# A change to a kernel

A Trainium2 kernel in Tile for eight cores. Each change is traced through the code before it is run; then its result is given, and at the end why.

## The reference

~~~python
import numpy as np
import jax
import jax.numpy as jnp
def _softmax(x, axis=-1):
    return jax.nn.softmax(x, axis=axis)
def _gelu(x):
    return jax.nn.gelu(x, approximate=True)
def _silu(x):
    return jax.nn.silu(x)
def _sigmoid(x):
    return jax.nn.sigmoid(x)
def _layernorm(x, axis=-1, eps=1e-05):
    m = jnp.mean(x, axis=axis, keepdims=True)
    v = jnp.var(x, axis=axis, keepdims=True)
    return (x - m) / jnp.sqrt(v + eps)
def _scatter_add(tgt, idx, src, axis=0):
    return tgt.at[idx].add(src)
def _segment_sum(src, seg, n):
    return jax.ops.segment_sum(src, seg, n)
kernel_name = 'mk_recurrent_d1_jaxref_r2_e02a45'
def setup_float32(seed: int=0):
    np.random.seed(seed)
    _w = jnp.asarray
    def _L0_attn_setup():
        import jax, jax.numpy as jnp
        import numpy as np
        TTT_LR = 0.01
        LN_EPS = 1e-05
        key = jax.random.key(0)
        ks = jax.random.split(key, 4)
        B, S, D, DS = (4, 1024, 512, 64)
        sc = 1.0 / np.sqrt(D).astype(np.float32)
        return {'x': jax.random.normal(ks[0], (B, S, D), dtype=jnp.float32), 'Wk': jax.random.normal(ks[1], (DS, D), dtype=jnp.float32) * sc, 'bk': jnp.zeros((DS,), jnp.float32), 'Wv': jax.random.normal(ks[2], (D, D), dtype=jnp.float32) * sc, 'bv': jnp.zeros((D,), jnp.float32), 'Wq': jax.random.normal(ks[3], (DS, D), dtype=jnp.float32) * sc, 'bq': jnp.zeros((DS,), jnp.float32), 'gamma': jnp.ones((D,), jnp.float32), 'beta': jnp.zeros((D,), jnp.float32)}
    _L0_attn_in = _L0_attn_setup()
    def _L0_ffn_setup():
        import jax, jax.numpy as jnp
        import numpy as np
        DIM = 512
        def _reference_tuple_inner(x, W_r, W_k, W_v, mu_r, mu_k):
            B, T, C = x.shape
            x_prev = jnp.concatenate([jnp.zeros((B, 1, C), x.dtype), x[:, :-1, :]], axis=1)
            xr = mu_r * x + (1.0 - mu_r) * x_prev
            xk = mu_k * x + (1.0 - mu_k) * x_prev
            r = jax.nn.sigmoid(jnp.einsum('btc,dc->btd', xr, W_r))
            k = jnp.einsum('btc,dc->btd', xk, W_k)
            k_act = jnp.square(jax.nn.relu(k))
            out = r * jnp.einsum('btc,dc->btd', k_act, W_v)
            new_state = x[:, -1, :]
            return (out, new_state)
        key = jax.random.key(0)
        ks = jax.random.split(key, 6)
        B, T, C = (8, 1024, DIM)
        x = jax.random.normal(ks[0], (B, T, C), dtype=jnp.float32)
        s = 1.0 / np.sqrt(C)
        W_r = jax.random.uniform(ks[1], (C, C), jnp.float32, -s, s)
        W_k = jax.random.uniform(ks[2], (C, C), jnp.float32, -s, s)
        W_v = jax.random.uniform(ks[3], (C, C), jnp.float32, -s, s)
        mu_r = jax.random.uniform(ks[4], (C,), jnp.float32)
        mu_k = jax.random.uniform(ks[5], (C,), jnp.float32)
        return {'x': x, 'W_r': W_r, 'W_k': W_k, 'W_v': W_v, 'mu_r': mu_r, 'mu_k': mu_k}
    _L0_ffn_in = _L0_ffn_setup()
    _d = {'L0_attn_x': _L0_attn_in['x'], 'L0_attn_Wk': _L0_attn_in['Wk'], 'L0_attn_bk': _L0_attn_in['bk'], 'L0_attn_Wv': _L0_attn_in['Wv'], 'L0_attn_bv': _L0_attn_in['bv'], 'L0_attn_Wq': _L0_attn_in['Wq'], 'L0_attn_bq': _L0_attn_in['bq'], 'L0_attn_gamma': _L0_attn_in['gamma'], 'L0_attn_beta': _L0_attn_in['beta'], 'L0_ffn_W_r': _L0_ffn_in['W_r'], 'L0_ffn_W_k': _L0_ffn_in['W_k'], 'L0_ffn_W_v': _L0_ffn_in['W_v'], 'L0_ffn_mu_r': _L0_ffn_in['mu_r'], 'L0_ffn_mu_k': _L0_ffn_in['mu_k']}
    _x0 = _d['L0_attn_x']
    _d['L0_attn_x'] = jax.random.normal(jax.random.fold_in(jax.random.key(0), 1), (2, 4096, 512), dtype=_x0.dtype)
    del _x0
    return _d
def reference_float32(L0_attn_x, L0_attn_Wk, L0_attn_bk, L0_attn_Wv, L0_attn_bv, L0_attn_Wq, L0_attn_bq, L0_attn_gamma, L0_attn_beta, L0_ffn_W_r, L0_ffn_W_k, L0_ffn_W_v, L0_ffn_mu_r, L0_ffn_mu_k):
    def _L0_attn_ref(x, Wk, bk, Wv, bv, Wq, bq, gamma, beta):
        import jax, jax.numpy as jnp
        import numpy as np
        TTT_LR = 0.01
        LN_EPS = 1e-05
        B, S, D = x.shape
        DS = Wk.shape[0]
        mu = jnp.mean(x, axis=-1, keepdims=True)
        var = jnp.mean((x - mu) ** 2, axis=-1, keepdims=True)
        h = (x - mu) * jax.lax.rsqrt(var + LN_EPS) * gamma + beta
        keys = jnp.einsum('bsd,ed->bse', h, Wk) + bk
        values = jnp.einsum('bsd,ed->bse', h, Wv) + bv
        queries = jnp.einsum('bsd,ed->bse', h, Wq) + bq
        def step(W, qkv):
            q_t, k_t, v_t = qkv
            y_t = jnp.einsum('bds,bs->bd', W, q_t)
            pred = jnp.einsum('bds,bs->bd', W, k_t)
            err = pred - v_t
            W = W - TTT_LR * err[:, :, None] * k_t[:, None, :]
            return (W, y_t)
        W0 = jnp.zeros((B, D, DS), x.dtype)
        qs = jnp.swapaxes(queries, 0, 1)
        ks_ = jnp.swapaxes(keys, 0, 1)
        vs = jnp.swapaxes(values, 0, 1)
        _, ys = jax.lax.scan(step, W0, (qs, ks_, vs))
        y = jnp.swapaxes(ys, 0, 1)
        return x + y
    def _L0_ffn_ref(x, W_r, W_k, W_v, mu_r, mu_k):
        import jax, jax.numpy as jnp
        import numpy as np
        DIM = 512
        def _reference_tuple_inner(x, W_r, W_k, W_v, mu_r, mu_k):
            B, T, C = x.shape
            x_prev = jnp.concatenate([jnp.zeros((B, 1, C), x.dtype), x[:, :-1, :]], axis=1)
            xr = mu_r * x + (1.0 - mu_r) * x_prev
            xk = mu_k * x + (1.0 - mu_k) * x_prev
            r = jax.nn.sigmoid(jnp.einsum('btc,dc->btd', xr, W_r))
            k = jnp.einsum('btc,dc->btd', xk, W_k)
            k_act = jnp.square(jax.nn.relu(k))
            out = r * jnp.einsum('btc,dc->btd', k_act, W_v)
            new_state = x[:, -1, :]
            return (out, new_state)
        return _reference_tuple_inner(x, W_r, W_k, W_v, mu_r, mu_k)[0]
    x = L0_attn_x
    xn = _layernorm(x, axis=-1)
    s = _L0_attn_ref(xn, L0_attn_Wk, L0_attn_bk, L0_attn_Wv, L0_attn_bv, L0_attn_Wq, L0_attn_bq, L0_attn_gamma, L0_attn_beta)
    g = _silu(_L0_ffn_ref(xn, L0_ffn_W_r, L0_ffn_W_k, L0_ffn_W_v, L0_ffn_mu_r, L0_ffn_mu_k))
    x = x + s * g
    return x
_drawn_inputs = setup_float32
def setup_float32(seed=0):
    import zlib
    import numpy as np
    out = dict(_drawn_inputs(seed))
    spreads = {'L0_attn_bk': (0.0, 0.1),
     'L0_attn_bv': (0.0, 0.8),
     'L0_attn_bq': (0.0, 0.465),
     'L0_attn_gamma': (1.0, 0.2),
     'L0_attn_beta': (0.0, 0.1)}
    factors = {'L0_ffn_mu_r': 2.817}
    for name, (base, spread) in spreads.items():
        noise = np.random.default_rng([zlib.crc32(name.encode()), seed]).standard_normal(out[name].shape)
        drawn = base * np.exp(spread * noise) if base else spread * noise
        out[name] = jnp.asarray(drawn.astype(out[name].dtype))
    for name, factor in factors.items():
        out[name] = (out[name] * factor).astype(out[name].dtype)
    return out
def setup_inputs():
    return {k: jnp.asarray(v).astype(jnp.bfloat16) for k, v in setup_float32(0).items()}
def reference(**inputs):
    out = reference_float32(**{k: v.astype(jnp.float32) for k, v in inputs.items()})
    return jax.tree.map(lambda v: v.astype(jnp.bfloat16), out)
~~~

## The kernel

This version passes the check below. Lines that stand in the diff are not repeated here, as marked.

~~~python
# ... lines 1 to 3 stand in the diff
from concourse.kernels.custom_comms.operand import get_peer_info
GROUPS = [list(range(8))]
ALU = mybir.AluOpType
ACT = mybir.ActivationFunctionType
BF = mybir.dt.bfloat16
F32 = mybir.dt.float32
LR = 0.01
# ... lines 11 to 35 stand in the diff
        for r in range(8):
            t[k, r] = (r // 4 == k // 4) and (r % 4 < k % 4)
        t[k, 8] = k % 4 != 0
    return t
def kernel(tc, ins, outs):
    nc = tc.nc
    x, out = ins["L0_attn_x"], outs[0]
    V, S, P, T = nc.vector, nc.scalar, nc.gpsimd, nc.tensor
    xf = x[:, :, :].flatten_outer_dims()
# ... lines 45 to 133 stand in the diff
            V.bn_aggr(mv[:, i, :], bs[:])
            if i % 2:
# ... lines 136 to 294 stand in the diff
        xnh = wk.tile([1, 512], BF, name="xnh")
        flag = wk.tile([1, 1], BF, name="flag")
# ... lines 297 to 302 stand in the diff
        ph = big()
# ... lines 304 to 324 stand in the diff
                pk = big()
                for cb in range(4):
                    T.matmul(pk[:], wkT[:, cb, 128 * d:128 * d + 128], xk[:, cb, hs], start=cb == 0, stop=cb == 3)
# ... lines 328 to 364 stand in the diff
~~~

## The check

Each version is built for the chip and then run in the instruction-level simulator with its race detector on. The run must end, and the outputs must be finite and agree with the reference within bounds. A version can fail by a data race, a semaphore race, a deadlock, NaN or inf, wrong values, a read of memory that it has not written, or a refusal by the build. The simulator fills memory that was never written with NaN and refuses most reads of bytes that still belong to an earlier tile. Tile gives a tile its slot at its first write; tiles of one tag take their slots in the order in which the code first writes them, while other ready work may be reordered; a deadlock over slots is found when the kernel is built. The race detector takes semaphore waits and drains, with what follows from them, as order. Queue order serves between TensorE's matmuls and transposes, except in the row-tile case below; on another engine it does not order a compute instruction's write after an earlier compute instruction's read, whatever the distance. It also counts as data races, when nothing orders them, two engines on one PSUM bank and 32-partition quadrant, reads included; two matmuls from different row tiles of one tiling mode into one bank and quadrant; and two Pool instructions in which different Q7 cores both read or both write the same 16 partitions, the cores being counted from each operand's start partition. A wait on an engine's compute instruction covers its earlier compute instructions. Most reads of SBUF or PSUM bytes last written under another tensor's name are refused, padding included.

## Change 1, to the kernel above

~~~diff
--- before.py
+++ after.py
@@ -1,3 +1,5 @@
+from contextlib import ExitStack
+import ml_dtypes
 import numpy as np
 from concourse import mybir, bass
 from concourse.libnrt import ArmIdentity, logical_to_physical_core_id
@@ -11,25 +13,31 @@
 EPS = 1e-5
 NT = 8
 def input_shard_spec():
-    return {}
+    c8 = ("core_a", "core_b", "hbm")
+    return {
+        "L0_attn_Wv": (c8, None),
+        "L0_attn_bv": (c8,),
+        "L0_ffn_W_k": (c8, None),
+        "L0_ffn_W_r": (c8, None),
+        "L0_ffn_W_v": (c8, None),
+    }
 def core(arm, r):
     base = arm.logical - arm.logical % 8
     return ArmIdentity(logical_to_physical_core_id(base + r, arm.node_id_4), n=128).pa
 def const_table():
-    t = np.zeros((128, 128 + 256 + 5 * 64 + 128), np.float32)
+    t = np.zeros((128, 832), np.float32)
     i = np.arange(128)[:, None]
     j = np.arange(128)[None, :]
     t[:, 0:128] = i == j
     t[:, 128:256] = i < j
-    t[:, 256:384] = i < j
     r = np.arange(128)[:, None] % 64
     c = np.arange(64)[None, :]
-    for l in range(1, 6):
+    t[:, 256:320] = r == c
+    for l in range(6):
         b = 1 << l
-        t[:, 384 + 64 * (l - 1):384 + 64 * l] = -1.0 * ((r // (2 * b) == c // (2 * b)) & (r // b % 2 == 1) & (c // b % 2 == 0))
-    t[:, 704:768] = -1.0 * ((r // 2 == c // 2) & (r % 2 == 1) & (c % 2 == 0))
-    t[:, 768:832] = -1.0 * ((r // 2 == c // 2) & (r % 2 == 0) & (c % 2 == 1))
-    return t
+        t[:, 320 + 64 * l:384 + 64 * l] = -1.0 * ((r // (2 * b) == c // (2 * b)) & (r // b % 2 == 1) & (c // b % 2 == 0))
+    t[:, 704:768] = -1.0 * ((r // 2 == c // 2) & (r % 2 == 0) & (c % 2 == 1))
+    return t.astype(ml_dtypes.bfloat16)
 def core_table():
     t = np.zeros((8, 16), np.float32)
     for k in range(8):
@@ -45,89 +53,206 @@
     of = out[:, :, :].flatten_outer_dims()
     ctab = nc.inline_tensor(const_table(), name="ctab")
     ktab = nc.inline_tensor(core_table(), name="ktab")
-    from contextlib import ExitStack
+    lo, hi = slice(0, 64), slice(64, 128)
     with ExitStack() as st:
         cp = st.enter_context(tc.sbuf_pool(name="cp", bufs=1))
         wk = st.enter_context(tc.sbuf_pool(name="wk", bufs=2))
         ps = st.enter_context(tc.psum_pool(name="ps", bufs=1))
-        def big(name="pw"):
-            return ps.tile([128, 512], F32, name=name, tag="pw", bufs=3)
-        def dps(name="pd"):
-            return ps.tile([128, 512], F32, name=name, tag="pd", bufs=3)
-        def tps(name="pt"):
-            return ps.tile([128, 1024], BF, name=name, tag="pt", bufs=2)
+        def big():
+            return ps.tile([128, 512], F32, name="pw", tag="pw", bufs=3)
+        def dps():
+            return ps.tile([128, 512], F32, name="pd", tag="pd", bufs=3)
+        def tps():
+            return ps.tile([128, 1024], BF, name="pt", tag="pt", bufs=2)
+        def sb(name, shape, dt=BF, tag=None):
+            return cp.tile(shape, dt, name=name, tag=tag or name)
+        wvx = sb("wvx", [128, 8, 384])
+        wx = sb("wx", [128, 8, 768])
+        ev = sb("ev", [128, 8, 576])
+        every = [sb(f"every{i}", [128, 7, 512]) for i in range(NT)]
+        cc = st.enter_context(tc.collective(replica_groups=GROUPS, shared_outs=[wvx[:], wx[:], ev[:]] + [e[:] for e in every], sems=3 + NT))
         pid = nc.sync.partition_id()
-        wkq = cp.tile([128, 512], BF, name="wkq")
-        nc.scalar.dma_start(out=wkq[0:64, :], in_=ins["L0_attn_Wk"][:, :])
-        nc.scalar.dma_start(out=wkq[64:128, :], in_=ins["L0_attn_Wq"][:, :])
-        ct = cp.tile([128, 832], F32, name="ct")
-        nc.scalar.dma_start(out=ct[:], in_=ctab[:, :])
-        par = cp.tile([16, 128], BF, name="par")
-        for k, n in enumerate(["L0_attn_gamma", "L0_attn_beta", "L0_ffn_mu_r", "L0_ffn_mu_k"]):
-            nc.scalar.dma_start(out=par[4 * k:4 * k + 4, :], in_=ins[n][:].rearrange("(a b) -> a b", a=4))
-        brow = cp.tile([1, 640], BF, name="brow")
-        nc.scalar.dma_start(out=brow[:, 0:64], in_=ins["L0_attn_bk"][:].unsqueeze(0))
-        nc.scalar.dma_start(out=brow[:, 64:128], in_=ins["L0_attn_bq"][:].unsqueeze(0))
-        nc.scalar.dma_start(out=brow[:, 128:640], in_=ins["L0_attn_bv"][:].unsqueeze(0))
-        xt = cp.tile([128, NT, 512], BF, name="xt")
+        xt = sb("xt", [128, NT, 512])
         for i in range(0, NT, 2):
             nc.sync.dma_start(out=xt[:, i:i + 2, :], in_=xf[bass.ds(pid * 1024 + i * 128, 256), :].rearrange("(i p) c -> p i c", p=128))
-        km = cp.tile([128, 16], F32, name="km")
+        wkq = sb("wkq", [128, 512])
+        wa = sb("wa", [128, 2, 512])
+        ct = sb("ct", [128, 832])
+        par = sb("par", [16, 128])
+        brow = sb("brow", [1, 192])
+        nc.scalar.dma_start(out=ct[:, 0:128], in_=ctab[:, 0:128])
+        nc.scalar.dma_start(out=wa[lo, 0, :], in_=ins["L0_attn_Wv"][:, :])
+        nc.scalar.dma_start(out=wa[hi, 0, :], in_=ins["L0_ffn_W_k"][:, :])
+        for k, n in enumerate(["L0_attn_gamma", "L0_attn_beta", "L0_ffn_mu_r", "L0_ffn_mu_k"]):
+            P.dma_start(out=par[4 * k:4 * k + 4, :], in_=ins[n][:].rearrange("(a b) -> a b", a=4))
+        P.dma_start(out=brow[:, 0:64], in_=ins["L0_attn_bq"][:].unsqueeze(0))
+        P.dma_start(out=brow[:, 64:128], in_=ins["L0_attn_bk"][:].unsqueeze(0))
+        P.dma_start(out=brow[:, 128:192], in_=ins["L0_attn_bv"][:].unsqueeze(0))
+        nc.scalar.dma_start(out=wkq[lo, :], in_=ins["L0_attn_Wq"][:, :])
+        nc.scalar.dma_start(out=wkq[hi, :], in_=ins["L0_attn_Wk"][:, :])
+        nc.scalar.dma_start(out=wa[lo, 1, :], in_=ins["L0_ffn_W_r"][:, :])
+        nc.scalar.dma_start(out=wa[hi, 1, :], in_=ins["L0_ffn_W_v"][:, :])
+        nc.scalar.dma_start(out=ct[:, 128:832], in_=ctab[:, 128:832])
+        km = sb("km", [128, 16], F32)
         nc.sync.dma_start(out=km[:], in_=ktab[bass.ds(pid, 1), :].partition_broadcast(128))
-        xh = cp.tile([1, 512], BF, name="xh")
+        xh = sb("xh", [1, 512])
         halo_row = nc.s_assert_within(pid * 1024 + 1023 - (pid > 0) * 1024, 0, 8191)
         nc.sync.dma_start(out=xh[:], in_=xf[bass.ds(halo_row, 1), :])
-        wnat = {}
-        for n in ["L0_attn_Wv", "L0_ffn_W_k", "L0_ffn_W_r", "L0_ffn_W_v"]:
-            w = cp.tile([128, 4, 512], BF, name="nat" + n, tag="nat", bufs=2)
-            nc.scalar.dma_start(out=w[:], in_=ins[n][:, :].rearrange("(e p) c -> p e c", p=128))
-            wnat[n] = w
-        eps = cp.tile([128, 1], F32, name="eps")
+        eps = sb("eps", [128, 1], F32)
         V.memset(eps[:], EPS)
-        ident = cp.tile([128, 128], BF, name="ident")
-        V.tensor_copy(ident[:], ct[:, 0:128])
-        mup = ct[:, 128:384]
-        pp = tps("pt")
+        warm = sb("warm", [128, 1], F32)
+        S.activation(warm[:], eps[:], ACT.Sqrt)
+        ident = ct[:, 0:128]
+        ones = sb("ones", [1, 128])
+        V.memset(ones[:], 1.0)
+        xn = sb("xn", [128, NT, 512])
+        mv = sb("mv", [128, NT, 2], F32)
+        rstd = sb("rstd", [128, NT], F32)
+        nmr = sb("nmr", [128, NT], F32)
+        r2 = sb("r2", [128, NT], F32)
+        xnT = sb("xnT", [128, 4, 1 + 1024])
+        kq = sb("kq", [128, NT, 128])
+        kqi = sb("kqi", [128, NT, 320])
+        nr = sb("nr", [128, NT, 320])
+        tt = sb("tt", [128, 2, NT, 64])
+        tf = sb("tf", [128, NT, 128])
+        z = sb("z", [128, NT, 192])
+        qa = sb("qa", [128, NT, 192])
+        ss = sb("ss", [128, NT, 512])
+        ah = sb("ah", [128, NT, 128])
+        pay = sb("pay", [128, 576])
+        vt = sb("vt", [128, NT, 512])
+        P.memset(kqi[lo, :, 0:256], 0.0)
+        pp = tps()
         T.transpose(pp[:, 0:16], par[:], ident[0:16, 0:16])
-        prm = cp.tile([128, 16], F32, name="prm")
+        prm = sb("prm", [128, 16], F32)
         V.tensor_copy(prm[:], pp[:, 0:16])
-        betab = cp.tile([128, 4, 128], BF, name="betab")
+        betab = sb("betab", [128, 4, 128])
         V.tensor_copy(betab[:], prm[:, 4:8].unsqueeze(2).to_broadcast([128, 4, 128]))
-        ones = cp.tile([1, 128], BF, name="ones")
-        V.memset(ones[:], 1.0)
-        wkqT = cp.tile([128, 4, 128], BF, name="wkqT")
-        pk = tps("pt")
-        for cb in range(4):
-            T.transpose(pk[:, 128 * cb:128 * cb + 128], wkq[:, 128 * cb:128 * cb + 128], ident[:])
-        S.copy(wkqT[:], pk[:, 0:512].rearrange("p (a b) -> p a b", a=4))
-        wkqg = cp.tile([128, 4, 128], BF, name="wkqg")
-        for cb in range(4):
-            V.tensor_scalar(wkqg[:, cb, :], wkqT[:, cb, :], prm[:, cb:cb + 1], None, ALU.mult)
-        pb = dps("pd")
+        pv1 = sb("pv1", [128, 384])
+        pv2 = sb("pv2", [128, 3, 4, 64])
+        wvp = sb("wvp", [128, 4, 64])
+        pt = tps()
+        for cb in range(4):
+            T.transpose(pt[:, 128 * cb:128 * cb + 128], wa[:, 0, 128 * cb:128 * cb + 128], ident)
+        pta = pt[:, 0:512].rearrange("p (c w j) -> p c w j", c=4, w=2)
+        S.copy(wvp[:], pta[:, :, 0, :])
+        V.tensor_tensor(pv1[:, 0:256].rearrange("p (c j) -> p c j", c=4), pta[:, :, 0, :], prm[:, 0:4].unsqueeze(2).to_broadcast([128, 4, 64]), ALU.mult)
+        S.copy(pv2[:, 0], pta[:, :, 1, :])
+        pb = dps()
+        for cb in range(4):
+            T.matmul(pb[:, 0:64], betab[:, cb, :], wvp[:, cb, :], start=cb == 0, stop=False)
+        T.matmul(pb[:, 0:64], ones[:], brow[:, 128:192], start=False, stop=True)
+        V.tensor_copy(pv1[:, 256:320], pb[:, 0:64])
+        V.tensor_tensor(pv1[:, 320:384], pb[:, 0:64], pv1[:, 256:320], ALU.subtract)
+        inc1 = cc.remote_dma_broadcast_einops(wvx[:], pv1[:], remote_sem=cc.sems[0], repeat="R p f -> S p R f")
+        cc.wait_inc(cc.sems[0], inc1, acquire=[wvx[:]])
+        wkqT = sb("wkqT", [128, 4, 128])
+        wkqg = sb("wkqg", [128, 4, 128])
+        pk = tps()
+        for cb in range(4):
+            T.transpose(pk[:, 128 * cb:128 * cb + 128], wkq[:, 128 * cb:128 * cb + 128], ident)
+        pka = pk[:, 0:512].rearrange("p (a b) -> p a b", a=4)
+        S.copy(wkqT[:], pka)
+        V.tensor_tensor(wkqg[:], pka, prm[:, 0:4].unsqueeze(2).to_broadcast([128, 4, 128]), ALU.mult)
+        pb = dps()
         for cb in range(4):
             T.matmul(pb[:, 0:128], betab[:, cb, :], wkqT[:, cb, :], start=cb == 0, stop=False)
         T.matmul(pb[:, 0:128], ones[:], brow[:, 0:128], start=False, stop=True)
-        bkq = cp.tile([128, 128], F32, name="bkq")
+        bkq = sb("bkq", [128, 128], F32)
         V.tensor_copy(bkq[:], pb[:, 0:128])
-        xn = cp.tile([128, NT, 512], BF, name="xn")
-        mv = cp.tile([128, NT, 2], F32, name="mv")
-        rstd = cp.tile([128, NT], F32, name="rstd")
-        r2 = cp.tile([128, NT], F32, name="r2")
-        xnT = cp.tile([128, 4, 1 + 1024], BF, name="xnT", tag="xnT", bufs=1)
-        kq = cp.tile([128, NT, 128], BF, name="kq")
-        kqi = cp.tile([64, NT, 320], BF, name="kqi")
-        V.tensor_copy(kqi[:, :, 256:320], ct[0:64, 0:64].unsqueeze(1).to_broadcast([64, NT, 64]))
-        nr = cp.tile([128, NT, 320], BF, name="nr")
-        tt = cp.tile([128, 2, NT, 64], BF, name="tt")
-        def wtrans(n, dst):
-            w = wnat[n]
-            for c2 in range(2):
-                pt = tps("pt")
-                for cc in range(2):
-                    cb = 2 * c2 + cc
-                    for e in range(4):
-                        T.transpose(pt[:, 512 * cc + 128 * e:512 * cc + 128 * e + 128], w[:, e, 128 * cb:128 * cb + 128], ident[:])
-                S.copy(dst[:, 2 * c2:2 * c2 + 2, :], pt[:].rearrange("p (a b) -> p a b", a=2))
+        pt = tps()
+        for cb in range(4):
+            T.transpose(pt[:, 128 * cb:128 * cb + 128], wa[:, 1, 128 * cb:128 * cb + 128], ident)
+        S.copy(pv2[:, 1:3].rearrange("p w c j -> p c w j"), pt[:, 0:512].rearrange("p (c w j) -> p c w j", c=4, w=2))
+        inc2 = cc.remote_dma_broadcast_einops(wx[:], pv2[:].rearrange("p w c j -> p (w c j)"), remote_sem=cc.sems[1], repeat="R p f -> S p R f")
+        cc.wait_inc(cc.sems[1], inc2, acquire=[wx[:]])
+        wx5 = wx[:].rearrange("p r (w c j) -> p w c r j", w=3, c=4)
+        wkT = sb("wkT", [128, 4, 512])
+        for cb in range(4):
+            P.tensor_copy(wkT[:, cb, :].rearrange("p (r j) -> p r j", r=8), wx5[:, 0, cb])
+        wv4 = wvx[:, :, 0:256].rearrange("p r (c j) -> p c r j", c=4)
+        bvt = sb("bvt", [128, 8, 64], F32)
+        V.tensor_tensor(bvt[:], wvx[:, :, 256:320], wvx[:, :, 320:384], ALU.add)
+        bv = bvt[:]
+        def chunk_front(h):
+            hs = slice(4 * h, 4 * h + 4)
+            pq = dps()
+            for k in range(4 * h, 4 * h + 4):
+                for cb in range(4):
+                    T.matmul(pq[:, 128 * (k % 4):128 * (k % 4) + 128], xnT[:, cb, 1 + 128 * k:129 + 128 * k], wkqg[:, cb, :], start=cb == 0, stop=cb == 3)
+            for k in range(4 * h, 4 * h + 4):
+                V.scalar_tensor_tensor(kq[:, k, :], pq[:, 128 * (k % 4):128 * (k % 4) + 128], r2[:, k:k + 1], bkq[:], ALU.mult, ALU.add)
+            pt = tps()
+            for k in range(4):
+                T.transpose(pt[:, 128 * k:128 * k + 128], kq[:, 4 * h + k, :], ident)
+            ptr = pt[:, 0:512].rearrange("p (a b) -> p a b", a=4)
+            S.copy(kqi[hi, hs, 0:128], ptr[hi])
+            V.tensor_copy(kqi[hi, hs, 128:256], ptr[lo])
+            P.tensor_scalar(nr[:, hs, 256:320], kq[:, hs, 64:128], LR, None, ALU.mult)
+            pc = dps()
+            for k in range(4 * h, 4 * h + 4):
+                for u in range(2):
+                    a = slice(64 * u, 64 * u + 64)
+                    T.matmul(pc[a, 64 * (k % 4):64 * (k % 4) + 64], kqi[hi, k, a], kqi[hi, k, a], start=True, stop=True)
+            for s in range(2):
+                t0 = wk.tile([128, 4, 64], BF, name="t0")
+                m = ct[:, 320:384] if s == 0 else ct[:, 704:768]
+                V.scalar_tensor_tensor(t0[:], pc[:, 0:256].rearrange("p (a b) -> p a b", a=4), LR, m.unsqueeze(1).to_broadcast([128, 4, 64]), ALU.mult, ALU.mult)
+                V.tensor_tensor(tt[:, s, hs], t0[:], ct[:, 256:320].unsqueeze(1).to_broadcast([128, 4, 64]), ALU.add)
+            for k2 in range(4 * h, 4 * h + 4, 2):
+                pg = dps()
+                for k in (k2, k2 + 1):
+                    T.matmul(pg[:, 256 * (k % 2):256 * (k % 2) + 256], kqi[:, k, 0:128], kqi[:, k, 0:256], start=True, stop=True)
+                V.scalar_tensor_tensor(nr[:, k2:k2 + 2, 0:256], pg[:].rearrange("p (a b) -> p a b", a=2), LR,
+                                       mu2[:].unsqueeze(1).to_broadcast([128, 2, 256]), ALU.mult, ALU.mult)
+        def level(h, l):
+            hs = slice(4 * h, 4 * h + 4)
+            ks = range(4 * h, 4 * h + 4)
+            pf = dps()
+            for k in ks:
+                for u in range(2):
+                    a = slice(64 * u, 64 * u + 64)
+                    T.matmul(pf[a, 64 * (k % 4):64 * (k % 4) + 64], nr[a, k, a], tt[a, 0, k, :], start=True, stop=True)
+            fn = wk.tile([128, 4, 64], BF, name="fn")
+            V.tensor_tensor(fn[:], pf[:, 0:256].rearrange("p (a b) -> p a b", a=4),
+                            ct[:, 320 + 64 * l:384 + 64 * l].unsqueeze(1).to_broadcast([128, 4, 64]), ALU.mult)
+            pu = dps()
+            for k in ks:
+                for u in range(2):
+                    a = slice(64 * u, 64 * u + 64)
+                    T.matmul(pu[a, 64 * (k % 4):64 * (k % 4) + 64], tt[a, 1, k, :], fn[a, k % 4, :], start=True, stop=True)
+            for k in ks:
+                for u in range(2):
+                    a = slice(64 * u, 64 * u + 64)
+                    T.matmul(pu[a, 256 + 64 * (k % 4):320 + 64 * (k % 4)], fn[a, k % 4, :], tt[a, 1, k, :], start=True, stop=True)
+            V.tensor_tensor(tt[:, :, hs], pu[:].rearrange("p (s a b) -> p s a b", s=2, a=4), tt[:, :, hs], ALU.add)
+        def merge(h):
+            hs = slice(4 * h, 4 * h + 4)
+            ks = range(4 * h, 4 * h + 4)
+            pf = dps()
+            for k in ks:
+                T.matmul(pf[hi, 64 * (k % 4):64 * (k % 4) + 64], nr[lo, k, hi], tt[lo, 0, k, :], start=True, stop=True)
+            fm = wk.tile([128, 4, 64], BF, name="fm")
+            S.mul(fm[hi], pf[hi, 0:256].rearrange("p (a b) -> p a b", a=4), -1.0)
+            S.copy(tf[lo, hs, lo], tt[lo, 0, hs])
+            S.copy(tf[hi, hs, hi], tt[hi, 0, hs])
+            pu = dps()
+            for k in ks:
+                T.matmul(pu[hi, 64 * (k % 4):64 * (k % 4) + 64], tt[hi, 1, k, :], fm[hi, k % 4, :], start=True, stop=True)
+            V.tensor_copy(tf[hi, hs, lo], pu[hi, 0:256].rearrange("p (a b) -> p a b", a=4))
+            for k2 in range(4 * h, 4 * h + 4, 2):
+                pz = dps()
+                for k in (k2, k2 + 1):
+                    T.matmul(pz[:, 192 * (k % 2):192 * (k % 2) + 192], tf[:, k, :], nr[:, k, 128:320], start=True, stop=True)
+                S.copy(z[:, k2:k2 + 2, :], pz[:, 0:384].rearrange("p (a b) -> p a b", a=2))
+            for k2 in range(4 * h, 4 * h + 4, 2):
+                pz = dps()
+                for k in (k2, k2 + 1):
+                    T.matmul(pz[:, 192 * (k % 2):192 * (k % 2) + 192], kq[:, k, :], z[:, k, :], start=True, stop=True)
+                V.tensor_tensor(qa[hi, k2:k2 + 2, :], kqi[hi, k2:k2 + 2, 128:320], pz[hi, 0:384].rearrange("p (a b) -> p a b", a=2), ALU.subtract)
+        mu2 = sb("mu2", [128, 256])
+        V.tensor_copy(mu2[:].rearrange("p (a b) -> p a b", a=2), ct[:, 128:256].unsqueeze(1).to_broadcast([128, 2, 128]))
         for i in range(NT):
             bs = wk.tile([128, 6], F32, name="bs")
             V.bn_stats(bs[:], xt[:, i, :])
@@ -136,159 +261,85 @@
                 a = slice(i - 1, i + 1)
                 S.activation(rstd[:, a], mv[:, a, 1], ACT.Sqrt, bias=eps[:])
                 V.reciprocal(rstd[:, a], rstd[:, a])
-                v2 = wk.tile([128, 2], F32, name="v2")
+                V.scalar_tensor_tensor(nmr[:, a], mv[:, a, 0], -1.0, rstd[:, a], ALU.mult, ALU.mult)
+                pt = tps()
+                for k in (i - 1, i):
+                    if k % 2:
+                        V.tensor_scalar(xn[:, k, :], xt[:, k, :], mv[:, k, 0:1], rstd[:, k:k + 1], ALU.subtract, ALU.mult)
+                    else:
+                        S.activation(xn[:, k, :], xt[:, k, :], ACT.Identity, bias=nmr[:, k:k + 1], scale=rstd[:, k:k + 1])
+                    for cb in range(4):
+                        o = 256 * cb + 128 * (k % 2)
+                        T.transpose(pt[:, o:o + 128], xn[:, k, 128 * cb:128 * cb + 128], ident)
+                S.copy(xnT[:, :, 1 + 128 * (i - 1):1 + 128 * (i + 1)], pt[:].rearrange("p (a b) -> p a b", a=4))
+            if i % 4 == 3:
+                a = slice(i - 3, i + 1)
+                v2 = wk.tile([128, 4], F32, name="v2")
                 V.tensor_tensor(v2[:], rstd[:, a], rstd[:, a], ALU.mult)
                 V.tensor_tensor(v2[:], v2[:], mv[:, a, 1], ALU.mult)
                 S.activation(r2[:, a], v2[:], ACT.Sqrt, bias=eps[:])
                 V.reciprocal(r2[:, a], r2[:, a])
-                pt = tps("pt")
-                for k in (i - 1, i):
-                    V.tensor_scalar(xn[:, k, :], xt[:, k, :], mv[:, k, 0:1], rstd[:, k:k + 1], ALU.subtract, ALU.mult)
-                    for cb in range(4):
-                        o = 256 * cb + 128 * (k % 2)
-                        T.transpose(pt[:, o:o + 128], xn[:, k, 128 * cb:128 * cb + 128], ident[:])
-                S.copy(xnT[:, :, 1 + 128 * (i - 1):1 + 128 * (i + 1)], pt[:].rearrange("p (a b) -> p a b", a=4))
-            if i % 4 == 3:
-                h = i // 4
-                pq = dps("pd")
-                for k in range(4 * h, 4 * h + 4):
-                    for cb in range(4):
-                        T.matmul(pq[:, 128 * (k % 4):128 * (k % 4) + 128], xnT[:, cb, 1 + 128 * k:129 + 128 * k], wkqg[:, cb, :], start=cb == 0, stop=cb == 3)
-                for k in range(4 * h, 4 * h + 4):
-                    V.scalar_tensor_tensor(kq[:, k, :], pq[:, 128 * (k % 4):128 * (k % 4) + 128], r2[:, k:k + 1], bkq[:], ALU.mult, ALU.add)
-                hs = slice(4 * h, 4 * h + 4)
-                P.tensor_scalar(nr[:, hs, 256:320], kq[:, hs, 0:64], LR, None, ALU.mult)
-                pt = tps("pt")
-                for k in range(4 * h, 4 * h + 4):
-                    for s in range(2):
-                        o = 256 * (k % 4) + 128 * s
-                        T.transpose(pt[0:64, o:o + 128], kq[:, k, 64 * s:64 * s + 64], ident[:])
-                S.copy(kqi[:, hs, 0:256], pt[0:64, :].rearrange("p (a b) -> p a b", a=4))
-                for k2 in range(4 * h, 4 * h + 4, 2):
-                    pg = dps("pd")
-                    for k in (k2, k2 + 1):
-                        T.matmul(pg[:, 256 * (k % 2):256 * (k % 2) + 256], kqi[:, k, 0:128], kqi[:, k, 0:256], start=True, stop=True)
-                    V.scalar_tensor_tensor(nr[:, k2:k2 + 2, 0:256], pg[:].rearrange("p (a b) -> p a b", a=2), LR,
-                                           mup.unsqueeze(1).to_broadcast([128, 2, 256]), ALU.mult, ALU.mult)
-        pc = dps("pd")
-        for k in range(NT):
-            for u in range(2):
-                a = slice(64 * u, 64 * u + 64)
-                T.matmul(pc[a, 64 * k:64 * k + 64], kqi[:, k, a], kqi[:, k, a], start=True, stop=True)
-        for s in range(2):
-            t0 = wk.tile([128, NT, 64], BF, name="t0")
-            V.scalar_tensor_tensor(t0[:], pc[:].rearrange("p (a b) -> p a b", a=NT), LR,
-                                   ct[:, 704 + 64 * s:768 + 64 * s].unsqueeze(1).to_broadcast([128, NT, 64]), ALU.mult, ALU.mult)
-            for u in range(2):
-                a = slice(64 * u, 64 * u + 64)
-                V.tensor_tensor(tt[a, s], t0[a], ct[a, 64 * u:64 * u + 64].unsqueeze(1).to_broadcast([64, NT, 64]), ALU.add)
+                chunk_front(i // 4)
+        V.tensor_copy(kqi[hi, :, 256:320], ct[hi, 256:320].unsqueeze(1).to_broadcast([64, NT, 64]))
+        P.memset(tf[lo, :, hi], 0.0)
+        P.memset(qa[lo], 0.0)
+        P.memset(ss[lo], 0.0)
+        P.memset(ss[hi, 0, :], 0.0)
+        P.memset(ah[:], 0.0)
         for l in range(1, 6):
-            pf = dps("pd")
-            for k in range(NT):
-                for u in range(2):
-                    a = slice(64 * u, 64 * u + 64)
-                    T.matmul(pf[a, 64 * k:64 * k + 64], nr[a, k, a], tt[a, 0, k, :], start=True, stop=True)
-            fn = wk.tile([128, NT, 64], BF, name="fn")
-            V.tensor_tensor(fn[:], pf[:].rearrange("p (a b) -> p a b", a=NT),
-                            ct[:, 384 + 64 * (l - 1):384 + 64 * l].unsqueeze(1).to_broadcast([128, NT, 64]), ALU.mult)
-            pu = [dps("pd"), dps("pd")]
-            for k in range(NT):
-                for u in range(2):
-                    a = slice(64 * u, 64 * u + 64)
-                    T.matmul(pu[0][a, 64 * k:64 * k + 64], tt[a, 1, k, :], fn[a, k, :], start=True, stop=True)
-            for k in range(NT):
-                for u in range(2):
-                    a = slice(64 * u, 64 * u + 64)
-                    T.matmul(pu[1][a, 64 * k:64 * k + 64], fn[a, k, :], tt[a, 1, k, :], start=True, stop=True)
-            for s in range(2):
-                V.tensor_tensor(tt[:, s], pu[s][:].rearrange("p (a b) -> p a b", a=NT), tt[:, s], ALU.add)
-        tf = cp.tile([128, NT, 128], BF, name="tf")
-        P.memset(tf[0:64, :, 64:128], 0.0)
-        lo, hi = slice(0, 64), slice(64, 128)
-        pf = dps("pd")
-        for k in range(NT):
-            T.matmul(pf[hi, 64 * k:64 * k + 64], nr[lo, k, hi], tt[lo, 0, k, :], start=True, stop=True)
-        fm = wk.tile([128, NT, 64], BF, name="fm")
-        S.mul(fm[hi], pf[hi, :].rearrange("p (a b) -> p a b", a=NT), -1.0)
-        P.tensor_copy(tf[lo, :, lo], tt[lo, 0])
-        P.tensor_copy(tf[hi, :, hi], tt[hi, 0])
-        pu = dps("pd")
-        for k in range(NT):
-            T.matmul(pu[hi, 64 * k:64 * k + 64], tt[hi, 1, k, :], fm[hi, k, :], start=True, stop=True)
-        V.tensor_copy(tf[hi, :, lo], pu[hi, :].rearrange("p (a b) -> p a b", a=NT))
-        z = cp.tile([128, NT, 192], BF, name="z")
-        qa = cp.tile([64, NT, 192], BF, name="qa")
-        for k2 in range(0, NT, 2):
-            pz = dps("pd")
-            for k in (k2, k2 + 1):
-                T.matmul(pz[:, 192 * (k % 2):192 * (k % 2) + 192], tf[:, k, :], nr[:, k, 128:320], start=True, stop=True)
-            S.copy(z[:, k2:k2 + 2, :], pz[:, 0:384].rearrange("p (a b) -> p a b", a=2))
-        for k2 in range(0, NT, 2):
-            pz = dps("pd")
-            for k in (k2, k2 + 1):
-                T.matmul(pz[0:64, 192 * (k % 2):192 * (k % 2) + 192], kq[:, k, 0:64], z[:, k, :], start=True, stop=True)
-            V.tensor_tensor(qa[:, k2:k2 + 2, :], kqi[:, k2:k2 + 2, 128:320], pz[0:64, 0:384].rearrange("p (a b) -> p a b", a=2), ALU.subtract)
-        wvT = cp.tile([128, 4, 512], BF, name="wvT", tag="wvT", bufs=1)
-        wtrans("L0_attn_Wv", wvT)
-        wvg = cp.tile([128, 4, 512], BF, name="wvg")
-        for cb in range(4):
-            P.tensor_scalar(wvg[:, cb, :], wvT[:, cb, :], prm[:, cb:cb + 1], None, ALU.mult)
-        pb = big()
-        for cb in range(4):
-            T.matmul(pb[:], betab[:, cb, :], wvT[:, cb, :], start=cb == 0, stop=False)
-        T.matmul(pb[:], ones[:], brow[:, 128:640], start=False, stop=True)
-        bv = cp.tile([128, 512], F32, name="bv")
-        V.tensor_copy(bv[:], pb[:])
-        vt = cp.tile([128, NT, 512], BF, name="vt")
-        for i in range(NT):
+            level(0, l)
+            level(1, l)
+        merge(0)
+        merge(1)
+        def vproj(i):
             pv = big()
             for cb in range(4):
-                T.matmul(pv[:], xnT[:, cb, 1 + 128 * i:129 + 128 * i], wvg[:, cb, :], start=cb == 0, stop=cb == 3)
-            V.scalar_tensor_tensor(vt[:, i, :], pv[:], r2[:, i:i + 1], bv[:], ALU.mult, ALU.add)
-        sh = cp.tile([64, NT, 512], BF, name="sh")
-        ah = cp.tile([64, NT, 64], BF, name="ah")
-        pay = cp.tile([64, 576], BF, name="pay")
-        ev = cp.tile([64, 8, 576], BF, name="ev")
-        every = [cp.tile([128, 7, 512], BF, name=f"every{i}") for i in range(NT)]
-        id64 = ident[0:64, 0:64]
-        cc = st.enter_context(tc.collective(replica_groups=GROUPS, shared_outs=[ev[:]] + [e[:] for e in every], sems=1 + NT))
+                T.matmul(pv[:], xnT[:, cb, 1 + 128 * i:129 + 128 * i], wv4[:, cb], start=cb == 0, stop=cb == 3)
+            V.scalar_tensor_tensor(vt[:, i, :].rearrange("p (r j) -> p r j", r=8), pv[:].rearrange("p (r j) -> p r j", r=8), r2[:, i:i + 1], bv, ALU.mult, ALU.add)
+        for i in range(NT):
+            vproj(i)
+        V.tensor_copy(ah[hi, 0, lo], ct[hi, 256:320])
         for c in range(NT):
-            pc_ = dps("pd")
-            T.matmul(pc_[0:64, :], z[:, c, 128:192], vt[:, c, :], start=True, stop=c == 0)
+            pc_ = dps()
+            T.matmul(pc_[:], z[:, c, 64:192], vt[:, c, :], start=True, stop=c == 0)
             if c:
-                T.matmul(pc_[0:64, :], qa[:, c, 128:192], sh[:, c, :], start=False, stop=True)
-            S.copy(sh[:, c + 1, :] if c < 7 else pay[:, 64:576], pc_[0:64, :])
-            pa = dps("pd")
+                T.matmul(pc_[:], qa[:, c, 64:192], ss[:, c, :], start=False, stop=True)
+            S.copy(ss[hi, c + 1, :] if c < 7 else pay[hi, 64:576], pc_[hi, :])
+            pa = dps()
             if c < 7:
-                T.matmul(pa[0:64, 0:64], qa[:, c, 128:192], ah[:, c, :] if c else id64, start=True, stop=True)
-                V.tensor_copy(ah[:, c + 1, :], pa[0:64, 0:64])
+                T.matmul(pa[:, 0:64], qa[:, c, 64:192], ah[:, c, lo], start=True, stop=True)
+                V.tensor_copy(ah[hi, c + 1, lo], pa[hi, 0:64])
             else:
-                T.matmul(pa[0:64, 0:64], ah[:, c, :], qa[:, c, 128:192], start=True, stop=True)
-                V.tensor_tensor(pay[:, 0:64], pa[0:64, 0:64], ct[0:64, 0:64], ALU.subtract)
-        inc = cc.remote_dma_broadcast_einops(ev[:], pay[:], remote_sem=cc.sems[0], repeat="R p f -> S p R f")
-        cc.wait_inc(cc.sems[0], inc, acquire=[ev[:]])
-        qat = cp.tile([64, NT, 128], BF, name="qat")
+                T.matmul(pa[hi, 0:64], ah[hi, c, lo], qa[hi, c, 128:192], start=True, stop=True)
+                V.tensor_tensor(pay[hi, 0:64], pa[hi, 0:64], ct[hi, 256:320], ALU.subtract)
+        inc = cc.remote_dma_broadcast_einops(ev[hi], pay[hi], remote_sem=cc.sems[2], repeat="R p f -> S p R f")
+        cc.wait_inc(cc.sems[2], inc, acquire=[ev[hi]])
+        mi = sb("mi", [128, 8, 64], tag="wkqT")
+        V.tensor_tensor(mi[hi], ct[hi, 256:320].unsqueeze(1).to_broadcast([64, 8, 64]), km[hi, 0:8].unsqueeze(2).to_broadcast([64, 8, 64]), ALU.mult)
         for k4 in range(2):
-            pz = dps("pd")
+            pz = dps()
             for k in range(4 * k4, 4 * k4 + 4):
-                T.matmul(pz[0:64, 128 * (k % 4):128 * (k % 4) + 128], ah[:, k, :] if k else id64, qa[:, k, 0:128], start=True, stop=True)
-            S.copy(qat[:, 4 * k4:4 * k4 + 4, :], pz[0:64, :].rearrange("p (a b) -> p a b", a=4))
-        mi = cp.tile([64, 8, 64], BF, name="mi")
-        for r in range(8):
-            P.tensor_scalar(mi[:, r, :], id64, km[0:64, r:r + 1], None, ALU.mult)
-        ea = cp.tile([64, 8, 64], BF, name="ea")
-        V.tensor_tensor(ea[:], ev[:, :, 0:64], km[0:64, 0:8].unsqueeze(2).to_broadcast([64, 8, 64]), ALU.mult)
-        es = cp.tile([64, 4, 64], BF, name="es")
-        V.tensor_tensor(es[:], ea[:, 0:4], ea[:, 4:8], ALU.add)
-        sin = [cp.tile([64, 512], BF, name=f"sin{i}") for i in range(3)]
+                T.matmul(pz[:, 128 * (k % 4):128 * (k % 4) + 128], ah[:, k, :], qa[:, k, 0:128], start=True, stop=True)
+            S.copy(qa[lo, 4 * k4:4 * k4 + 4, 0:128], pz[lo, :].rearrange("p (a b) -> p a b", a=4))
+        ea = sb("ea", [128, 8, 64], tag="wkqg")
+        V.tensor_tensor(ea[hi], ev[hi, :, 0:64], km[hi, 0:8].unsqueeze(2).to_broadcast([64, 8, 64]), ALU.mult)
+        es = sb("es", [128, 4, 64])
+        V.tensor_tensor(es[hi], ea[hi, 0:4], ea[hi, 4:8], ALU.add)
+        sin = [sb(f"sin{i}", [128, 512], tag=t) for i, t in enumerate(["wkq", "betab"])]
         for i in range(3):
-            pi = dps("pd")
-            T.matmul(pi[0:64, :], mi[:, i, :], ev[:, i, 64:576], start=True, stop=False)
-            T.matmul(pi[0:64, :], mi[:, 4 + i, :], ev[:, 4 + i, 64:576], start=False, stop=i == 0)
+            pi = dps()
+            o = pi[hi, :] if i < 2 else pi[lo, :]
+            T.matmul(o, mi[hi, i, :], ev[hi, i, 64:576], start=True, stop=False)
+            T.matmul(o, mi[hi, 4 + i, :], ev[hi, 4 + i, 64:576], start=False, stop=i == 0)
             if i:
-                T.matmul(pi[0:64, :], id64, sin[i - 1][:], start=False, stop=False)
-                T.matmul(pi[0:64, :], es[:, i, :], sin[i - 1][:], start=False, stop=True)
-            V.tensor_copy(sin[i][:], pi[0:64, :])
+                T.matmul(o, ct[hi, 256:320], sin[i - 1][hi], start=False, stop=False)
+                T.matmul(o, es[hi, i, :], sin[i - 1][hi], start=False, stop=True)
+            if i < 2:
+                V.tensor_copy(sin[i][hi], o)
+            else:
+                V.tensor_copy(ss[lo, 0, :], o)
+                for c in range(1, NT):
+                    V.tensor_copy(ss[lo, c, :], ss[lo, 0, :])
         bsh = wk.tile([1, 6], F32, name="bsh")
         mvh = wk.tile([1, 2], F32, name="mvh")
         rh = wk.tile([1, 1], F32, name="rh")
@@ -297,6 +348,7 @@
         V.bn_stats(bsh[:], xh[:])
         V.bn_aggr(mvh[:], bsh[:])
         S.activation(rh[:], mvh[:, 1:2], ACT.Sqrt, bias=eps[0:1])
+        S.activation(warm[0:1, :], rh[:], ACT.Silu)
         V.reciprocal(rh[:], rh[:])
         V.tensor_scalar(xnh[:], xh[:], mvh[:, 0:1], rh[:], ALU.subtract, ALU.mult)
         V.tensor_copy(flag[:], km[0:1, 8:9])
@@ -304,21 +356,16 @@
         for cb in range(4):
             T.matmul(ph[:, cb:cb + 1], xnh[:, 128 * cb:128 * cb + 128], flag[:], start=True, stop=True)
         V.tensor_copy(xnT[:, :, 0:1], ph[:, 0:4].unsqueeze(2))
-        wkT = cp.tile([128, 4, 512], BF, name="wkT")
-        wtrans("L0_ffn_W_k", wkT)
-        wrT = cp.tile([128, 4, 512], BF, name="wrT")
-        wtrans("L0_ffn_W_r", wrT)
-        wfT = cp.tile([128, 4, 512], BF, name="wfT", tag="wvT", bufs=1)
-        wtrans("L0_ffn_W_v", wfT)
-        dT = cp.tile([128, 4, 1024], BF, name="dT")
-        xk = cp.tile([128, 4, 1024], BF, name="xk")
+        dT = sb("dT", [128, 4, 1024])
+        xk = sb("xk", [128, 4, 1024])
         xr = dT
         for cb in range(4):
-            V.tensor_tensor(dT[:, cb, :], xnT[:, cb, 1:1025], xnT[:, cb, 0:1024], ALU.subtract)
+            P.tensor_tensor(dT[:, cb, :], xnT[:, cb, 1:1025], xnT[:, cb, 0:1024], ALU.subtract)
             V.scalar_tensor_tensor(xk[:, cb, :], dT[:, cb, :], prm[:, 12 + cb:13 + cb], xnT[:, cb, 0:1024], ALU.mult, ALU.add)
         for cb in range(4):
-            V.scalar_tensor_tensor(xr[:, cb, :], dT[:, cb, :], prm[:, 8 + cb:9 + cb], xnT[:, cb, 0:1024], ALU.mult, ALU.add)
-        ka = cp.tile([128, 4, 1024], BF, name="ka", tag="xnT", bufs=1)
+            S.activation(dT[:, cb, :], dT[:, cb, :], ACT.Copy, scale=prm[:, 8 + cb:9 + cb])
+            P.tensor_tensor(xr[:, cb, :], dT[:, cb, :], xnT[:, cb, 0:1024], ALU.add)
+        ka = sb("ka", [128, 4, 1024])
         for h in range(2):
             hs = slice(512 * h, 512 * h + 512)
             for d in range(4):
@@ -328,37 +375,34 @@
                 rl = wk.tile([128, 512], BF, name="rl")
                 S.activation(rl[:], pk[:], ACT.Relu)
                 V.tensor_tensor(ka[:, d, hs], rl[:], rl[:], ALU.mult)
-        fin = [xt[:, i, :] for i in range(NT)]
         for i in range(NT):
             a = slice(128 * i, 128 * i + 128)
             pr = big()
             for cb in range(4):
-                T.matmul(pr[:], xr[:, cb, a], wrT[:, cb, :], start=cb == 0, stop=cb == 3)
-            th = wk.tile([128, 512], BF, name="th")
+                T.matmul(pr[:], xr[:, cb, a], wx5[:, 1, cb], start=cb == 0, stop=cb == 3)
+            th = wk.tile([128, 512], BF, name="th", bufs=4)
             S.activation(th[:], pr[:], ACT.Tanh, scale=0.5)
             pv = big()
             for cb in range(4):
-                T.matmul(pv[:], ka[:, cb, a], wfT[:, cb, :], start=cb == 0, stop=cb == 3)
-            pr2 = wk.tile([128, 512], BF, name="pr2")
-            V.scalar_tensor_tensor(pr2[:], th[:], 1.0, pv[:], ALU.add, ALU.mult)
+                T.matmul(pv[:], ka[:, cb, a], wx5[:, 2, cb], start=cb == 0, stop=cb == 3)
+            V.scalar_tensor_tensor(th[:], th[:], 1.0, pv[:], ALU.add, ALU.mult)
             g = wk.tile([128, 512], BF, name="g")
-            S.activation(g[:], pr2[:], ACT.Silu, scale=0.5)
+            S.activation(g[:], th[:], ACT.Silu, scale=0.5)
             py = big()
-            T.matmul(py[:], ident[:], xn[:, i, :], start=True, stop=False)
+            T.matmul(py[:], ident, xn[:, i, :], start=True, stop=False)
             T.matmul(py[:], z[:, i, 0:128], vt[:, i, :], start=False, stop=False)
-            if i:
-                T.matmul(py[:], qa[:, i, 0:128], sh[:, i, :], start=False, stop=False)
-            T.matmul(py[:], qat[:, i, :], sin[2][:], start=False, stop=True)
+            T.matmul(py[:], qa[:, i, 0:128], ss[:, i, :], start=False, stop=True)
             V.tensor_tensor(g[:], py[:], g[:], ALU.mult)
-            P.tensor_tensor(fin[i], g[:], xt[:, i, :], ALU.add)
+            P.tensor_tensor(xt[:, i, :], g[:], xt[:, i, :], ALU.add)
             for arm in tc.SwitchCoreId([mybir.EngineType.Pool], n=128):
                 r = arm.logical % 8
                 if r == 0:
                     n = sum(get_peer_info(core(arm, s), arm.pa).peer_dma_mask.bit_count() for s in range(1, 8))
-                    cc.wait_inc(cc.sems[1 + i], n, acquire=[every[i][:]])
+                    cc.wait_inc(cc.sems[3 + i], n, acquire=[every[i][:]])
                 else:
                     info = get_peer_info(arm.pa, core(arm, 0))
-                    cc.remote_dma(every[i][:, r - 1], fin[i], remote_sem=cc.sems[1 + i], pid=info.peer_pid, routing_id=info.peer_routing_id, dma_engine_mask=info.peer_dma_mask)
+                    cc.remote_dma(every[i][:, r - 1], xt[:, i, :], remote_sem=cc.sems[3 + i], pid=info.peer_pid, routing_id=info.peer_routing_id, dma_engine_mask=info.peer_dma_mask)
+            ov = of.rearrange("(r i p) c -> i p r c", r=8, i=NT)[i]
             with tc.If(pid == 0):
-                nc.sync.dma_start(out=of.rearrange("(r i p) c -> i p r c", r=8, i=NT)[i][:, 0, :], in_=fin[i])
-                nc.sync.dma_start(out=of.rearrange("(r i p) c -> i p r c", r=8, i=NT)[i][:, 1:8, :], in_=every[i][:])
+                nc.sync.dma_start(out=ov[:, 0, :], in_=xt[:, i, :])
+                nc.sync.dma_start(out=ov[:, 1:8, :], in_=every[i][:])
~~~

### Trace

1. Hunks in order.
   - Imports: `ExitStack` and `ml_dtypes`.
   - Shard spec: `L0_attn_Wv`, `L0_attn_bv` and three ffn weights are cut 8 ways on dim 0 (64 rows a core). The constant table becomes bf16 with a new column map.
   - Setup: tiles are made early, and `cc` opens with `sems=3 + NT`. Weight shards are transposed and broadcast into `wvx` (sem 0) and `wx` (sem 1). q and k swap places, and `kqi`, `qa`, `ss`, `ah` move to partitions 64-127. Helpers `chunk_front`, `level` and `merge` use tags pd and pt.
   - Layernorm loop: even tiles normalise on ScalarE, and `v2` covers four columns.
   - Scan: five levels over two halves, Pool memsets, the chain over `ss`/`ah`, and the `ev[hi]` broadcast on sem 2. Tags `wkq`, `betab`, `wkqT`, `wkqg` are reused.
   - Halo and FFN: a warm Silu, Pool and ScalarE in the token shift, and `ka` on its own tag.
   - Final loop: weights come from `wx5`, `th` has bufs=4, one matmul replaces two, and sems are 3+i.

2. Constant columns. Identity is 0:128, `i < j` is 128:256, `r == c` is 256:320. Level l sits at 320+64l, so l=0 is 320:384 and l=5 is 640:704. The mirror mask is 704:768. `chunk_front` takes 320:384 for s=0 and 704:768 for s=1, the former 704 and 768 blocks. `level` with l=1 takes 384:448, as before. All values are 0, 1 or -1, exact in bf16. `mu2` doubles 128:256. This closes.

3. Weight gather. `wa[:, 0]` holds Wv rows in lo and W_k rows in hi. A transpose of 128 columns gives `(w j)` per `c`, so `pta[:, :, 0, :]` is Wv. Each `pv1` is 256+64+64 = 384 wide, matching `wvx`; `pv2` is 3*4*64 = 768, matching `wx`. `wx5[:, 1, cb]` is 8 by 64 with output column 64r+j. That equals the original row order if shard order is rank order; the mapping from shard axes to rank is not printed. The bias travels as a bf16 part plus its remainder, and `bvt` adds them.

4. Can the early broadcasts deadlock? Send 1 needs `par` and `brow`, whose Pool DMAs precede it, and PE/DVE work that needs no later Pool result. `wait_inc` on sem 0 follows the send, and send 2 needs no peer's second send. Sems 0, 1, 2 and 3..10 are eleven distinct ones, and `3 + NT` is 11. Each slot of a shared buffer is filled by one send, so there is no reuse hazard. This closes.

5. Swapped q and k. `wkq[lo]` is Wq and `brow[:, 0:64]` is bq; k is columns 64:128. After the transpose, `ptr[hi]` is k and goes to `kqi[hi, hs, 0:128]`; `ptr[lo]` is q and goes to 128:256. `nr[:, hs, 256:320]` takes k. The Gram matmul contracts 128 rows; lo rows are zero by `P.memset(kqi[lo, :, 0:256], 0.0)`. `kqi[lo, :, 256:320]` is never written, but its only possible reader slices `kqi[hi, ..., 128:320]`. This closes.

6. PSUM. Tags pw 3, pd 3, pt 2 make 8 banks. In `level`, u=0 uses row tile 0 into partitions 0-63 and u=1 row tile 64 into 64-127, so no quadrant sees two row tiles. `pc` uses only row tile 64. In `merge`, `pf[hi]` sees only the lo row tile and `pu[hi]` only hi. `pi` uses row tile 64 alone. Each single matmul has start=True; clearing bits does not alter data under the PSUM page of the Trainium skill, and those groups do not accumulate. In `pi` and `pc_`, one group owns the bank. The slot order pf, pu, pf, pu never needs more than the reader of an earlier tile. This closes.

7. Two engines on one bank: `S.copy(kqi[hi...], ptr[hi])` and `V.tensor_copy(..., ptr[lo])` touch different quadrants. `wvp`, `pv1`, `pv2` read the same `pt` from S and V; Tile serialises same-bank pairs within a tensor.

8. Chain. At c=0, `z[:, 0, 64:192]` gives 128 outputs, of which rows 64-127 are the state update, copied to `ss[hi, 1]`. At c=3 the second matmul adds `qa[:, 3, 64:192]` times `ss[:, 3]`; lo of both is zero. At c=7 the result goes to `pay[hi, 64:576]`. `ah[hi, 0, lo]` is the identity, copied after the memset of `ah`. At the end `pa[hi, 0:64]` is the transposed product, minus identity. Only hi of `pay` and `ev` is sent and read.

9. Folded input state. `pz[lo]` is `ah` transposed times `qa`, put in `qa[lo, ..., 0:128]`; `ss[lo, c]` gets the third input state. `qa[:, i, 0:128]` times `ss[:, i]` then sums both former terms. For i=0, `ss[hi, 0]` is zero. `sin` has two entries, and i=2 reads `sin[1]` and writes `ss[lo, 0]`. All eight `ss[lo, c]` are filled before the final loop. This closes.

10. Reused tags: `sin0` (1024 bytes) follows `wkq`, `sin1` follows `betab`, `mi` follows `wkqT`, `ea` follows `wkqg`. All old readers end by `chunk_front(1)`, and new reads are of hi, which is written first.

11. SBUF bytes per partition. Shared 6144+12288+9216+57344 = 84992. Up to `xh` another 14656 gives 99648; eps, warm, ones, xn and statistics 8672 give 108320; `xnT` to `vt` 50336 gives 158656. The rest of cp is 38176, reaching 196832. wk: t0, fn, fm 3072, small ones 384, xnh 2048, rl 2048, th 4096, g 2048, total 13696. The sum is 210528. Against about 212992 usable there remain 2464 bytes. It fits narrowly, unless the collective reserves space, which is not printed.

12. Operands. `ACT.Copy` with a `[128,1]` scale and `ACT.Identity` with pointer bias and scale match the engine's scale and bias form. Pool operands are all SBUF. DVE pairs of SBUF inputs start in one quadrant (hi with hi). In-place `dT` goes P, V read, S, P, ordered by tracked dependencies.

13. Pool cores. `P.memset(ss[hi, 0, :], 0.0)` starts at partition 64, so cores 0-3 write 64-127; `P.memset(ah[:], 0.0)` has cores 4-7 write there, with no data dependency between them. Is that a race? The bytes are in different tiles, and same-byte clashes get waits from Tile. Read as a rule on partitions alone, the pair would count. The removed `P.tensor_copy(tf[hi, :, lo]...)`-style copy from partition 64 followed the full-width `nr` Pool write with no printed byte dependency either, which does not settle it.

14. Weighing: algebra, slots, semaphores and space close. The remaining risks are the Pool memset pair (data race) and the thin space margin. The riskiest new access is the dual use of `ss[lo]`, zero in the chain and later the input state; it is closed by the write `V.tensor_copy(ss[lo, 0, :], o)`, which depends through `ev` on `pay` and so on the chain. A pass is forecast, with a data race as the main alternative.

Verdict before the run: it passes the check (chance of passing: 62 in 100).

### Result

The version passed the check.

## Why change 1 passed

A near version produced NaN or inf:

~~~text
concourse.bass_interp.WorkerFailure: Worker process crashed during simulation: 8 (exit code 1)
Worker 8 raised bass_rust.NonfiniteError: pv1_201 has 128 nan elements, 0.26041666666666663%
~~~

From that version to this one:

~~~diff
--- before.py
+++ after.py
@@ -65,6 +65,6 @@
         def tps():
             return ps.tile([128, 1024], BF, name="pt", tag="pt", bufs=2)
-        def sb(name, shape, dt=BF):
-            return cp.tile(shape, dt, name=name)
+        def sb(name, shape, dt=BF, tag=None):
+            return cp.tile(shape, dt, name=name, tag=tag or name)
         wvx = sb("wvx", [128, 8, 384])
         wx = sb("wx", [128, 8, 768])
@@ -144,5 +144,6 @@
             T.matmul(pb[:, 0:64], betab[:, cb, :], wvp[:, cb, :], start=cb == 0, stop=False)
         T.matmul(pb[:, 0:64], ones[:], brow[:, 128:192], start=False, stop=True)
-        V.tensor_copy(pv1[:, 256:384].bitcast(F32), pb[:, 0:64])
+        V.tensor_copy(pv1[:, 256:320], pb[:, 0:64])
+        V.tensor_tensor(pv1[:, 320:384], pb[:, 0:64], pv1[:, 256:320], ALU.subtract)
         inc1 = cc.remote_dma_broadcast_einops(wvx[:], pv1[:], remote_sem=cc.sems[0], repeat="R p f -> S p R f")
         cc.wait_inc(cc.sems[0], inc1, acquire=[wvx[:]])
@@ -172,5 +173,7 @@
             P.tensor_copy(wkT[:, cb, :].rearrange("p (r j) -> p r j", r=8), wx5[:, 0, cb])
         wv4 = wvx[:, :, 0:256].rearrange("p r (c j) -> p c r j", c=4)
-        bv = wvx[:, :, 256:384].bitcast(F32)
+        bvt = sb("bvt", [128, 8, 64], F32)
+        V.tensor_tensor(bvt[:], wvx[:, :, 256:320], wvx[:, :, 320:384], ALU.add)
+        bv = bvt[:]
         def chunk_front(h):
             hs = slice(4 * h, 4 * h + 4)
@@ -312,5 +315,5 @@
         inc = cc.remote_dma_broadcast_einops(ev[hi], pay[hi], remote_sem=cc.sems[2], repeat="R p f -> S p R f")
         cc.wait_inc(cc.sems[2], inc, acquire=[ev[hi]])
-        mi = sb("mi", [128, 8, 64])
+        mi = sb("mi", [128, 8, 64], tag="wkqT")
         V.tensor_tensor(mi[hi], ct[hi, 256:320].unsqueeze(1).to_broadcast([64, 8, 64]), km[hi, 0:8].unsqueeze(2).to_broadcast([64, 8, 64]), ALU.mult)
         for k4 in range(2):
@@ -319,9 +322,9 @@
                 T.matmul(pz[:, 128 * (k % 4):128 * (k % 4) + 128], ah[:, k, :], qa[:, k, 0:128], start=True, stop=True)
             S.copy(qa[lo, 4 * k4:4 * k4 + 4, 0:128], pz[lo, :].rearrange("p (a b) -> p a b", a=4))
-        ea = sb("ea", [128, 8, 64])
+        ea = sb("ea", [128, 8, 64], tag="wkqg")
         V.tensor_tensor(ea[hi], ev[hi, :, 0:64], km[hi, 0:8].unsqueeze(2).to_broadcast([64, 8, 64]), ALU.mult)
         es = sb("es", [128, 4, 64])
         V.tensor_tensor(es[hi], ea[hi, 0:4], ea[hi, 4:8], ALU.add)
-        sin = [sb(f"sin{i}", [128, 512]) for i in range(2)]
+        sin = [sb(f"sin{i}", [128, 512], tag=t) for i, t in enumerate(["wkq", "betab"])]
         for i in range(3):
             pi = dps()
~~~

The place that broke is the value bias, which both versions carry inside the bf16 tile `pv1` with more than bf16 precision. The passing lines keep each stored element an ordinary bf16 number. `V.tensor_copy(pv1[:, 256:320], pb[:, 0:64])` stores the rounded bias, and `V.tensor_tensor(pv1[:, 320:384], pb[:, 0:64], pv1[:, 256:320], ALU.subtract)` stores the remainder. The receiver adds them into the fp32 tile `bvt`.

The near version wrote raw fp32 into the same columns through `pv1[:, 256:384].bitcast(F32)`. Seen as bf16, half of those 128 columns hold the low 16 bits of an fp32 number, which can form a NaN pattern. The rule comes from the message: finiteness was tested on `pv1` elements, and the error names `pv1_201`. Its 128 NaN elements are 128/49152 = 0.2604% of a 128 by 384 tile. The bias row is the same in all partitions, because `betab` and `ones` are broadcast, so 128 is likely one column across all partitions.

The fp32 values themselves were not NaN: the passing version makes the same `pb` and rounds it into `pv1` without a NaN. The near version viewed them as F32 again on receipt. The finding therefore likely concerns the checker's view; no chip run is shown.

The trace in hindsight. The forecast was right. Step 3 reached the deciding lines, "The bias travels as a bf16 part plus its remainder", but did not say that this keeps every bf16 element finite. Step 14 instead ranked `ss[lo]` as the riskiest access.

Step 11 is false in "The rest of cp is 38176": its tiles sum to 38208, so the totals are 196864 and 210560, leaving about 2,300 bytes, not 2464. Step 13 misquotes the removed line: it was `P.tensor_copy(tf[hi, :, hi], tt[hi, 0])`, not `tf[hi, :, lo]`.

The shard mapping in step 3 and the collective's space in step 11 rested on unprinted facts; the pass settles both for the checker. It also shows that the memset pair of step 13 is not reported, without showing what orders it.

To carry over. When a change packs fp32 bits into a bf16 tile through a bitcast, check whether the halves can read as NaN in the tile's own dtype; a rounded part plus a remainder avoids that.
